# A change to a kernel

A Trainium2 kernel in raw Bass. Each change is traced through the code before it is run; then its result is given, and at the end why.

## The inputs

The reference program's inputs, by name, type and shape:

~~~text
x: float32 [8, 112, 256]
ctx_512: float32 [8, 375, 128]
L0_attn_Wih_q: float32 [1024, 256]
L0_attn_Whh_q: float32 [1024, 256]
L0_attn_b_q: float32 [1024]
L0_attn_Wih_k: float32 [1024, 256]
L0_attn_Whh_k: float32 [1024, 256]
L0_attn_b_k: float32 [1024]
L0_attn_Wq1: float32 [64, 256]
L0_attn_bq1: float32 [64]
L0_attn_Wq2: float32 [1024, 64]
L0_attn_bq2: float32 [1024]
L0_attn_Wk1: float32 [64, 256]
L0_attn_bk1: float32 [64]
L0_attn_Wk2: float32 [256, 64]
L0_attn_bk2: float32 [256]
L0_attn_Wv: float32 [256, 256]
L0_attn_bv: float32 [256]
L0_attn_Wo: float32 [256, 1024]
L0_xattn_Wq: float32 [256, 256]
L0_xattn_bq: float32 [256]
L0_xattn_Wk: float32 [128, 256]
L0_xattn_bk: float32 [256]
L0_xattn_Wv: float32 [128, 256]
L0_xattn_bv: float32 [256]
L0_ffn_w_gate: int32 [768, 256]
L0_ffn_w_up: int32 [768, 256]
L0_ffn_w_down: int32 [256, 768]
L1_attn_Wq: float32 [256, 256]
L1_attn_bq: float32 [256]
L1_attn_Wk: float32 [256, 256]
L1_attn_bk: float32 [256]
L1_attn_Wv: float32 [256, 256]
L1_attn_bv: float32 [256]
L1_attn_Wo: float32 [256, 256]
L1_attn_bo: float32 [256]
L1_xattn_Wq: float32 [256, 256]
L1_xattn_bq: float32 [256]
L1_xattn_Wk: float32 [128, 256]
L1_xattn_bk: float32 [256]
L1_xattn_Wv: float32 [128, 256]
L1_xattn_bv: float32 [256]
L1_xattn_Wo: float32 [256, 256]
L1_xattn_bo: float32 [256]
L1_ffn_gate_w: float32 [9, 256]
L1_ffn_dyn_gate_w: float32 [8, 128, 256]
L1_ffn_dyn_up_w: float32 [8, 128, 256]
L1_ffn_dyn_down_w: float32 [8, 256, 128]
L1_ffn_sh_gate_w: float32 [1, 512, 256]
L1_ffn_sh_up_w: float32 [1, 512, 256]
L1_ffn_sh_down_w: float32 [1, 256, 512]
L2_attn_Wq: float32 [256, 1024]
L2_attn_Wk: float32 [256, 512]
L2_attn_Wv: float32 [256, 512]
L2_attn_Wo: float32 [1024, 256]
L2_xattn_ln1_g: float32 [256]
L2_xattn_ln1_b: float32 [256]
L2_xattn_ln2_g: float32 [256]
L2_xattn_ln2_b: float32 [256]
L2_xattn_a1_wq: float32 [16, 256, 32]
L2_xattn_a1_wk: float32 [16, 256, 32]
L2_xattn_a1_wv: float32 [16, 256, 32]
L2_xattn_a1_li1_w: float32 [512, 256]
L2_xattn_a1_li1_b: float32 [256]
L2_xattn_a1_lnx_g: float32 [256]
L2_xattn_a1_lnx_b: float32 [256]
L2_xattn_a1_lny_g: float32 [256]
L2_xattn_a1_lny_b: float32 [256]
L2_xattn_a1_ln3_g: float32 [256]
L2_xattn_a1_ln3_b: float32 [256]
L2_xattn_a1_li2_w: float32 [256, 1024]
L2_xattn_a1_li2_b: float32 [1024]
L2_xattn_a1_li3_w: float32 [1024, 256]
L2_xattn_a1_li3_b: float32 [256]
L2_xattn_a2_wq: float32 [16, 256, 32]
L2_xattn_a2_wk: float32 [16, 128, 32]
L2_xattn_a2_wv: float32 [16, 128, 32]
L2_xattn_a2_li1_w: float32 [512, 256]
L2_xattn_a2_li1_b: float32 [256]
L2_xattn_a2_lnx_g: float32 [256]
L2_xattn_a2_lnx_b: float32 [256]
L2_xattn_a2_lny_g: float32 [128]
L2_xattn_a2_lny_b: float32 [128]
L2_xattn_a2_ln3_g: float32 [256]
L2_xattn_a2_ln3_b: float32 [256]
L2_xattn_a2_li2_w: float32 [256, 1024]
L2_xattn_a2_li2_b: float32 [1024]
L2_xattn_a2_li3_w: float32 [1024, 256]
L2_xattn_a2_li3_b: float32 [256]
L2_ffn_w1_w: float32 [1024, 256]
L2_ffn_w1_s: float32 [1024]
L2_ffn_w2_w: float32 [1024, 256]
L2_ffn_w2_s: float32 [1024]
L2_ffn_h1_w: float32 [1024, 1024]
L2_ffn_h1_s: float32 [1024]
L2_ffn_h2_w: float32 [1024, 1024]
L2_ffn_h2_s: float32 [1024]
L2_ffn_w3_w: float32 [256, 1024]
L2_ffn_w3_s: float32 [256]
L3_attn_Wp: float32 [256, 40]
L3_attn_bp: float32 [40]
L3_attn_Wv: float32 [256, 256]
L3_attn_Wo: float32 [256, 256]
L3_xattn_Wq: float32 [256, 256]
L3_xattn_Wkv: float32 [512, 128]
L3_xattn_Wo: float32 [256, 256]
L3_ffn_gate_w: float32 [1024, 256]
L3_ffn_up_w: float32 [1024, 256]
L3_ffn_down_w: float32 [256, 1024]
L3_ffn_s_in: float32 [1]
L3_ffn_s_in_down: float32 [1]
~~~

## The kernel

This version passes the check below. Parts that the changes do not touch are left out, as marked.

~~~python
import numpy as np
import concourse.bass as bass
import concourse.mybir as mybir
from concourse.alu_op_type import AluOpType as ALU
F32 = mybir.dt.float32
BF16 = mybir.dt.bfloat16
I32 = mybir.dt.int32
ACT = mybir.ActivationFunctionType
AX = mybir.AxisListType.X
P = 128
B, S, D = 8, 112, 256
T = B * S
KD = D // P
CK, CD = 375, 128
CC = 3
CR = CK // CC
HALF = B // 2
HT = HALF * S
EPS = 1e-5
MASKED = -1e30
CHUNKS = [(c * CR, CR) for c in range(CC)]
class Signal:
    def __init__(self, nc, stack, name, step=1):
        self.sem = stack.enter_context(nc.semaphore(name))
        self.step, self.sent, self.base = step, 0, 0
    def up(self):
        self.sent += self.step
        return self.sem, self.step
    def __call__(self, n):
        return self.sem, self.base + n * self.step
    def now(self):
        return self.sem, self.sent
    def count(self):
        return (self.sent - self.base) // self.step
class Signals:
    def __init__(self, nc, stack):
        self.every = []
        def new(name):
            self.every.append(Signal(nc, stack, name))
            return self.every[-1]
        self.stage_done = new("stage_done")
        self.vstep = new("vstep")
        self.gstep = new("gstep")
        self.astep = new("astep")
        self.stat_ready = new("stat_ready")
        self.rstd_ready = new("rstd_ready")
# ... lines 47 to 52 stand in the diff
        self.k_full = new("k_full")
        self.k_ready = new("k_ready")
        self.v_full = new("v_full")
        self.v_ready = new("v_ready")
        self.sc_full = new("sc_full")
        self.masked = new("masked")
        self.nmax_ready = new("nmax_ready")
        self.exp_done = new("exp_done")
        self.divided = new("divided")
        self.pt_full = new("pt_full")
        self.pt_ready = new("pt_ready")
        self.pt_v = new("pt_v")
        self.pt_a = new("pt_a")
        self.val_full = new("val_full")
        self.own_ready = new("own_ready")
        self.o_ready = new("o_ready")
        self.oT_full = new("oT_full")
        self.oT_ready = new("oT_ready")
        self.y_full = new("y_full")
        self.y_read = new("y_read")
        self.x_ready = new("x_ready")
        self.x3_ready = new("x3_ready")
        self.x3T_full = new("x3T_full")
        self.x3T_ready = new("x3T_ready")
        self.xm_ready = new("xm_ready")
        self.hid_full = new("hid_full")
        self.hid_ready = new("hid_ready")
        self.near_full = new("near_full")
        self.near_ready = new("near_ready")
        self.rot_ready = new("rot_ready")
        self.up_full = new("up_full")
        self.silu_ready = new("silu_ready")
        self.h_ready = new("h_ready")
        self.down_full = new("down_full")
        self.gates_full = new("gates_full")
        self.gates_sum = new("gates_sum")
        self.gates_in = new("gates_in")
        self.act_sig = new("act_sig")
        self.act_tanh = new("act_tanh")
        self.cell_ready = new("cell_ready")
        self.tc_ready = new("tc_ready")
        self.h_parts = new("h_parts")
        self.h_kept = new("h_kept")
        self.whh_a = new("whh_a")
        self.whh_g = new("whh_g")
        self.route_in = new("route_in")
        self.route_out = new("route_out")
        self.count_full = new("count_full")
        self.rows_ready = new("rows_ready")
        self.sel_ready = new("sel_ready")
        self.diff_ready = new("diff_ready")
        self.exps_ready = new("exps_ready")
        self.shared_u = new("shared_u")
        self.shared_h = new("shared_h")
        self.acc_ready = new("acc_ready")
        self.ctx_stat = new("ctx_stat")
        self.ctx_rstd = new("ctx_rstd")
        self.cn_ready = new("cn_ready")
        self.cT_full = new("cT_full")
        self.cT_ready = new("cT_ready")
        self.path_full = new("path_full")
        self.path_ready = new("path_ready")
        self.feat_ready = new("feat_ready")
        self.feat_full = new("feat_full")
        self.masked_g = new("masked_g")
        self.wq_ready = new("wq_ready")
        self.tp16_full = new("tp16_full")
        self.tp16_done = new("tp16_done")
        self.quant_ready = new("quant_ready")
        self.fn_ready = new("fn_ready")
        self.fT_full = new("fT_full")
        self.fT_ready = new("fT_ready")
        self.h_hi = new("h_hi")
        self.h_mid = new("h_mid")
        self.xw_in = new("xw_in")
        self.whh_scaled = new("whh_scaled")
        self.zeroed = new("zeroed")
        self.share_ready = new("share_ready")
        self.sums_ready = new("sums_ready")
        self.last_ready = new("last_ready")
# ... lines 133 to 147 left out
        self.mem, self.start, self.at, self.end = mem, start, start, start + words
# ... lines 149 to 175 left out
        self.nc, self.stack, self.ins, self.layouts, self.out = nc, stack, ins, layouts, out
# ... lines 177 to 180 left out
        ps = stack.enter_context(nc.psum_tensor("banks", [P, 8, 512], F32))
        self.mem, self.banks = mem, ps
        self.bank = lambda n, parts=P, cols=512: ps[0:parts, n, 0:cols]
# ... lines 184 to 190 left out
        self.A = Region(mem, whole.at, 22528)
# ... lines 192 to 206 left out
        self.at = {}
# ... lines 208 to 226 left out
        self.at[key] = n
# ... lines 228 to 260 left out
    SP, PE, A, V, G = nc.sync, nc.tensor, nc.scalar, nc.vector, nc.gpsimd
# ... lines 262 to 279 left out
def norm_half_rows(k, half, src, xn, before):
# ... lines 281 to 290 left out
    if before:
        V.wait_ge(*s.xT_full(2 * before))
# ... lines 293 to 295 left out
def norm_half_turned(k, xT, before, first=0):
    s, V = k.s, k.nc.vector
    for j in range(HALF // 2):
        V.wait_ge(*s.xT_full(2 * before + j + 1))
        V.tensor_copy(xT[:, :, 2 * j:2 * j + 2, :], k.bank(first + j, P, 2 * KD * S).rearrange(
            "p (j k s) -> p k j s", j=2, k=KD)).then_inc(*s.xT_ready.up())
# ... lines 302 to 314 left out
        ins = G.tensor_tensor(k.ahead, k.ahead, rows[0:S, n, :], op)
# ... lines 316 to 326 left out
def norm_half_pe(k, xn, before, first=0):
    s, PE = k.s, k.nc.tensor
    for j in range(HALF):
        if j % 2 == 0:
            k.fill(first + j // 2, s.xT_ready(2 * before + j // 2 + 1))
# ... lines 332 to 335 left out
        if j % 2:
            ins.then_inc(*s.xT_full.up())
class Attention:
# ... lines 339 to 424 left out
    def pe(self):
# ... lines 426 to 429 left out
        for step, b, i in self.order():
# ... lines 431 to 495 left out
            elif step == "xT":
# ... lines 497 to 499 left out
                bank = k.next_bank(("xT", b), s.xT_ready(b + 1))
                for t in range(KD):
                    ins = k.tp(k.bank(bank, P, KD * S)[:, t * S:(t + 1) * S], xn[:, t * P:(t + 1) * P])
                ins.then_inc(*s.xT_full.up())
            elif step == "q":
                PE.wait_ge(*s.xT_ready(b + 1))
# ... lines 506 to 531 left out
    def wait_keys(self, b):
        self.nc.tensor.wait_ge(*self.s.xT_ready(b + 1))
    def key_source(self):
        return [self.xT[:, j, :] for j in range(KD)]
    def act(self):
        k, s, A = self.k, self.s, self.nc.scalar
        H, Q, G, C, nk = self.H, self.Q, self.G, self.C, self.nk
        self.act_begin()
        for step, b, i in self.order():
            u = self.bufs[b % 2]
            if step == "scores" and self.wide:
# ... lines 543 to 546 left out
                A.activation(self.P_both[gi % 2][:, n % Q, :], k.bank((b * H + n) % 3, S, nk), ACT.Exp,
                             bias=u["nmax"][:, n:n + 1], scale=1.0,
                             accum_out=u["total"][:, n:n + 1]).then_inc(*s.exp_done.up())
            elif step == "weigh":
# ... lines 551 to 558 left out
                for h in range(Q):
                    A.activation(P_sb[:, h, :], src[:, h, :], ACT.Exp, bias=u["nmax"][:, n + h:n + h + 1], scale=1.0,
# ... lines 561 to 568 left out
            elif step == "k":
# ... lines 570 to 574 left out
                else:
                    for t in range(n):
                        ins = A.activation(kT[:, t0 + t, :], bk[:, t * nk:(t + 1) * nk], ACT.Identity,
                                           bias=self.k_bias[:, t0 + t:t0 + t + 1], scale=1.0)
                    ins.then_inc(*s.k_ready.up())
            else:
                self.act_more(step, b, i, u)
    def act_more(self, step, b, i, u):
        pass
    def dve(self):
# ... lines 585 to 587 left out
        for step, b, i in self.order():
# ... lines 589 to 609 left out
            elif step == "turn" and i[1] != 1:
                (g, c), gi = i, b * G + i[0]
                rows, PT_sb = self.chunks[c][1], self.PT_both[gi % 2]
                pt = k.bank(4 + c if self.wide else 4 + g % 2, rows, Q * S)
# ... lines 614 to 616 left out
                if self.keepT is not None:
                    V.tensor_tensor(PT_sb[0:rows, c, :].rearrange("p (h s) -> p h s", h=Q),
                                    pt.rearrange("p (h s) -> p h s", h=Q),
                                    self.keepT[0:rows, :].unsqueeze(1).broadcast_to([rows, Q, S]),
                                    ALU.mult).then_inc(*s.pt_v.up())
                else:
                    V.tensor_copy(PT_sb[0:rows, c, :], pt).then_inc(*s.pt_v.up())
# ... lines 624 to 677 left out
            elif step == "xT":
                V.wait_ge(*s.xT_full(b + 1))
# ... lines 680 to 694 left out
    def dve_query(self, b, u, ps):
# ... lines 696 to 699 left out
        if self.q_bias is None:
            V.tensor_scalar(q, ps, self.scale, None, ALU.mult).then_inc(*s.q_ready.up())
        else:
            V.scalar_tensor_tensor(out=q, in0=ps, scalar=self.scale,
# ... lines 704 to 731 left out
    def dve_turned(self, pt):
        self.nc.vector.tensor_copy(self.xT, pt).then_inc(*self.s.xT_ready.up())
# ... lines 734 to 737 left out
        for step, b, i in self.order():
# ... lines 739 to 756 left out
class Tiled(Attention):
# ... lines 758 to 760 left out
    def __init__(self, k):
        super().__init__(k)
# ... lines 763 to 780 left out
        for at, (b, g) in enumerate(groups):
# ... lines 782 to 809 left out
    def pe_more(self, step, b, i, u):
# ... lines 811 to 863 left out
        else:
            super().pe_more(step, b, i, u)
    def act_weigh(self, u, b, i, r):
        gi, n = 4 * b + i, self.head(i, r)
        self.nc.scalar.activation(self.P_both[gi % 2][:, r, :], self.k.bank(r, S, CK), ACT.Exp,
                                  bias=u["nmax"][:, 4 * i + r:4 * i + r + 1], scale=1.0,
                                  accum_out=u["total"][:, n:n + 1]).then_inc(*self.s.exp_done.up())
    def act_more(self, step, b, i, u):
        k, s, A = self.k, self.s, self.nc.scalar
        if step == "low":
            gi = 4 * b + i
            A.wait_ge(*s.nmax_ready(2 * gi + 1))
            if gi >= 2:
                A.wait_ge(*s.pt_full(CC * (gi - 1)))
            self.act_weigh(u, b, i, 0)
            self.act_weigh(u, b, i, 1)
        elif step == "high":
            A.wait_ge(*s.nmax_ready(2 * (4 * b + i) + 2))
            self.act_weigh(u, b, i, 2)
            self.act_weigh(u, b, i, 3)
        elif step == "turn4" and i[1] == 0:
            (g, c), gi = i, 4 * b + i[0]
            A.wait_ge(*s.pt_full(CC * gi + c + 1))
            if gi >= 2:
                A.wait_ge(*s.val_full(gi - 1))
            A.copy(self.PT_both[gi % 2][0:CR, c, :],
                   k.bank(k.at["turn", gi, c], CR, 4 * S)).then_inc(*s.pt_a.up())
        elif step == "inverse":
            A.wait_ge(*s.r_full(b + 1))
            if b:
                A.wait_ge(*s.oT_ready(b))
            A.copy(self.R.rearrange("p t s -> p (t s)"),
                   k.bank(k.at["inverse", b], P, self.tiles * S)).then_inc(*s.r_ready.up())
        else:
            super().act_more(step, b, i, u)
    def dve_more(self, step, b, i, u):
# ... lines 900 to 931 left out
        else:
            super().dve_more(step, b, i, u)
    def pool_more(self, step, b, i, u):
# ... lines 935 to 944 left out
        else:
            super().pool_more(step, b, i, u)
# ... lines 947 to 949 left out
    def dve_parity(self):
# ... lines 951 to 953 left out
        V.tensor_scalar(self.parity, self.parity, self.scale, None, ALU.mult).then_inc(*s.vstep.up())
# ... lines 955 to 960 left out
    def dve_query(self, b, u, ps):
        s, V = self.s, self.nc.vector
        if not self.par:
            return super().dve_query(b, u, ps)
# ... lines 965 to 972 left out
    def dve_value(self, u, i, rows, bk):
        s, V = self.s, self.nc.vector
        if not self.par:
            return super().dve_value(u, i, rows, bk)
# ... lines 977 to 996 left out
class TiledSelf(Tiled):
    nk = S
    keep = None
    def __init__(self, k):
        super().__init__(k)
# ... lines 1002 to 1038 left out
    def pe_more(self, step, b, i, u):
# ... lines 1040 to 1075 left out
        else:
            super().pe_more(step, b, i, u)
    def act_more(self, step, b, i, u):
        k, s, A = self.k, self.s, self.nc.scalar
        if step == "inverse":
            pass
        elif step == "weights":
            A.wait_ge(*s.nmax_ready(4 * b + i + 1))
            if b:
                A.wait_ge(*s.pt_full(4 * (b - 1) + i + 1))
            for g in range(4):
                n = self.head(g, i)
                A.activation(self.P_all[:, i, g, :], k.bank(i, S, 4 * S)[:, g * S:(g + 1) * S], ACT.Exp,
                             bias=u["nmax"][:, 4 * i + g:4 * i + g + 1], scale=1.0,
                             accum_out=u["total"][:, n:n + 1]).then_inc(*s.exp_done.up())
        elif step == "turned":
            if i:
                A.wait_ge(*s.pt_full(4 * b + i + 1))
                if b:
                    A.wait_ge(*s.val_full(b))
                A.copy(self.PT_all[:, i, :], k.bank(4 + i % 2, S, 4 * S)).then_inc(*s.pt_a.up())
        else:
            super().act_more(step, b, i, u)
    def dve_more(self, step, b, i, u):
# ... lines 1100 to 1123 left out
        else:
            super().dve_more(step, b, i, u)
    def pool_more(self, step, b, i, u):
# ... lines 1127 to 1131 left out
        else:
            super().pool_more(step, b, i, u)
DEPTH = 5
class Recurrence:
    GT = 8
    def __init__(self, k):
# ... lines 1138 to 1140 left out
        self.bias = k.load("l0a_bias", k.biases)
# ... lines 1142 to 1158 left out
        at = lambda first, n: flat[:, first - 3 * n * B:first + n * B].rearrange("p (s c) -> p s c", s=4)
# ... lines 1160 to 1166 left out
    def pe(self):
# ... lines 1168 to 1170 left out
        for half in range(2):
            PE.wait_ge(*s.xT_ready(2 * half + 2))
# ... lines 1173 to 1208 left out
    def act(self):
        k, s, A = self.k, self.s, self.nc.scalar
        A.wait_ge(*k.landed["l0a_whh"].now())
        for l in range(2):
            for at, n, scale in ((0, 4, 0.25), (4, 2, 0.5), (6, 2, 0.25)):
                blocks = self.raw[:, l, :, at * P:(at + n) * P]
                ins = A.activation(blocks, blocks, ACT.Copy, scale=scale)
# ... lines 1216 to 1225 left out
        for t in range(S):
            for l in range(2):
# ... lines 1228 to 1236 left out
                A.activation(self.tc[:, l], self.gates[:, l, 0], ACT.Tanh, scale=0.5).then_inc(*s.tc_ready.up())
# ... lines 1238 to 1265 left out
    def dve(self):
# ... lines 1267 to 1273 left out
        for half in range(2):
            for n in range(2 * GT):
# ... lines 1276 to 1279 left out
                V.tensor_scalar(dst, k.bank(at % 4, P, HT).rearrange("p (b t) -> p b t", b=HALF),
                                self.bias["b_lstm"][:, n:n + 1], 1.0 if g in (4, 5) else 0.5, ALU.add,
# ... lines 1282 to 1315 left out
class Causal(Attention):
# ... lines 1317 to 1322 left out
        self.P = [take(2, 4, S, parts=S) for _ in range(2)]
# ... lines 1324 to 1330 left out
        for step, b, i in self.order():
# ... lines 1332 to 1355 left out
    def act(self):
        k, s, A = self.k, self.s, self.nc.scalar
        for step, b, i in self.order():
            n = self.units * b + i
            if step == "exp":
                for h in range(2):
# ... lines 1362 to 1364 left out
                    for j in range(4):
                        at, weights = 4 * h + j, self.P[n % 2][:, h, j, :]
                        A.activation(weights, weights, ACT.Exp,
                                     bias=self.nmax[n % 2][:, at:at + 1], scale=1.0,
                                     accum_out=self.total[n % 2][:, at:at + 1]).then_inc(*s.exp_done.up())
            else:
                self.act_more(step, b, i)
# ... lines 1372 to 1374 left out
        for step, b, i in self.order():
# ... lines 1376 to 1404 left out
        for step, b, i in self.order():
# ... lines 1406 to 1416 left out
class L0Attn(Causal):
# ... lines 1418 to 1422 left out
    def __init__(self, k, lstm):
        super().__init__(k)
        self.w, self.bias, self.hs = lstm.w, lstm.bias, lstm.hs
# ... lines 1426 to 1484 left out
    def act_more(self, step, b, i):
        k, s, A = self.k, self.s, self.nc.scalar
        if step == "values":
            n = 2 * b + i
            A.wait_ge(*s.val_full(n + 1))
            if b >= 2:
                A.wait_ge(*s.y_full(b - 1))
            A.copy(self.oT[b % 2][:, 4 * i:4 * i + 4, :].rearrange("p t s -> p (t s)"),
                   k.bank(6 + n % 2, P, 4 * S)).then_inc(*s.oT_ready.up())
    def dve_begin(self):
        s, V = self.s, self.nc.vector
        V.tensor_scalar(self.bq2s, self.bias["bq2"], 0.125, None, ALU.mult).then_inc(*s.vstep.up())
        V.wait_ge(*s.vstep.now())
    def dve_more(self, step, b, i):
        k, s, V = self.k, self.s, self.nc.vector
        if step == "hid":
# ... lines 1501 to 1503 left out
            V.tensor_scalar(self.r1[:, i, :], k.bank(k.at["hid", b, i], P, S),
                            self.bias[("bq1", "bk1")[i]], 0.0, ALU.add, ALU.max).then_inc(*s.hid_ready.up())
# ... lines 1506 to 1514 left out
        elif step == "keys":
# ... lines 1516 to 1518 left out
            for h in range(2):
                V.tensor_tensor(self.kT[b % 2][:, 2 * h:2 * h + 2, :],
                                k.bank(k.at["keys", b, h], P, 2 * S).rearrange("p (t s) -> p t s", t=2),
                                self.bias["bk2"][:, 2 * h:2 * h + 2].unsqueeze(2).broadcast_to([P, 2, S]),
                                ALU.add).then_inc(*s.k_ready.up())
        elif step == "v":
# ... lines 1525 to 1527 left out
            V.tensor_tensor(self.v[b % 3], k.bank(k.at["v", b], S, D), self.bias["bv"][0:S, :],
# ... lines 1529 to 1536 left out
class CrossL0(Attention):
# ... lines 1538 to 1544 left out
        self.xn, self.xT, self.ctx = take(D, parts=S), two(KD, S), [take(CK) for _ in range(3)]
        self.q, self.kT, self.v = two(KD, S), two(KD, CK), [take(CC, D) for _ in range(3)]
        self.P, self.PT = two(CK, parts=S), take(CC, S)
# ... lines 1548 to 1570 left out
    def pe(self):
# ... lines 1572 to 1574 left out
        for step, b in self.order():
            xT, ctx = self.xT[b % 2], self.ctx[b % 3]
            if step == "xT":
                PE.wait_ge(*s.xn_ready(b + 1))
                bank = k.next_bank(("xT", b), s.xT_ready(b + 1))
                for t in range(KD):
                    ins = k.tp(k.bank(bank, P, KD * S)[:, t * S:(t + 1) * S], self.xn[:, t * P:(t + 1) * P])
                ins.then_inc(*s.xT_full.up())
# ... lines 1583 to 1594 left out
            elif step == "q":
                PE.wait_ge(*s.xT_ready(b + 1))
# ... lines 1597 to 1627 left out
    def act(self):
        k, s, A = self.k, self.s, self.nc.scalar
        A.wait_ge(*k.landed["l0x"].now())
        for step, b in self.order():
            if step == "xT":
                A.wait_ge(*s.xT_full(b + 1))
                if b >= 2:
                    A.wait_ge(*s.q_full(b - 1))
                A.copy(self.xT[b % 2].rearrange("p j s -> p (j s)"),
                       k.bank(k.at["xT", b], P, KD * S)).then_inc(*s.xT_ready.up())
# ... lines 1638 to 1641 left out
            elif step == "convert":
                A.wait_ge(*k.landed["l0f"].now())
                A.activation(*self.conversions[b], ACT.Copy, scale=1.0 / 127.0)
            elif step == "keys":
                if b >= 2:
                    A.wait_ge(*s.sc_full(b - 1))
                for t in range(KD):
                    A.wait_ge(*s.k_full(KD * b + t + 1))
                    A.activation(self.kT[b % 2][:, t, :], k.bank(k.at["keys", b, t], P, CK), ACT.Identity,
                                 bias=self.w["bk"][:, t:t + 1], scale=1.0).then_inc(*s.k_ready.up())
            elif step == "sc":
# ... lines 1653 to 1656 left out
                A.activation(self.P[b % 2], k.bank(b % 2, S, CK), ACT.Exp, bias=self.nmax[b % 2], scale=1.0,
                             accum_out=self.total[b % 2]).then_inc(*s.exp_done.up())
    def dve(self):
        k, s, V, w = self.k, self.s, self.nc.vector, self.w
        V.wait_ge(*k.landed["l0x"].now())
        for step, b in self.order():
            if step == "stats":
                self.dve_stats(k.x[:, b, :])
            elif step == "xn":
                if b:
                    V.wait_ge(*s.xT_full(b))
# ... lines 1668 to 1715 left out
        for step, b in self.order():
# ... lines 1717 to 1729 left out
class Cross(Tiled):
    hd = 16
    scale, k_pieces, qm = 0.25, KD, None
# ... lines 1733 to 1739 left out
    def __init__(self, k, pack):
        super().__init__(k)
# ... lines 1742 to 1744 left out
        self.xn, self.xT, self.ctx = take(D, parts=S), take(KD, S), take(2, CK)
# ... lines 1746 to 1765 left out
    def wait_keys(self, b):
        self.batch = b
        self.nc.tensor.wait_ge(*(self.k.ctx(b) if b else self.k.first_landed.now()))
    def key_source(self):
        return [self.ctx[:, self.batch % 2, :] if self.batch else self.k.first_ctx[:, 0:CK]]
class CrossL3(Cross):
    def __init__(self, k):
        super().__init__(k, "l3x")
        self.row_stats = Region(k.mem, k.small.at + 112, 16).take(16, parts=S)
    def order(self):
        for step in super().order():
# ... lines 1777 to 1782 left out
    def dve_more(self, step, b, i, u):
# ... lines 1784 to 1789 left out
        else:
            super().dve_more(step, b, i, u)
    def pool_more(self, step, b, i, u):
# ... lines 1793 to 1795 left out
        else:
            super().pool_more(step, b, i, u)
class L1Attn(TiledSelf):
    hd = 16
    scale, k_pieces, key_step, share, near, qm = 0.25, 1, 2, 0.6, True, None
# ... lines 1801 to 1806 left out
    def __init__(self, k):
        super().__init__(k)
        w = self.w = k.packs["l1a"]
        take = buffers(k.work, k.extra, k.extra_b)
        self.xn, self.xT = take(D, parts=S), take(KD, S)
# ... lines 1812 to 1825 left out
    def pe_more(self, step, b, i, u):
# ... lines 1827 to 1835 left out
        else:
            super().pe_more(step, b, i, u)
    def act_more(self, step, b, i, u):
        k, s, A = self.k, self.s, self.nc.scalar
        if step == "near":
            A.wait_ge(*s.near_full(b + 1))
            A.copy(u["near"].rearrange("p t s -> p (t s)"),
                   k.bank(k.at["near", b], P, KD * S)).then_inc(*s.near_ready.up())
        else:
            super().act_more(step, b, i, u)
    def pool_more(self, step, b, i, u):
# ... lines 1847 to 1851 left out
        else:
            super().pool_more(step, b, i, u)
class L2Attn(Causal):
# ... lines 1855 to 1857 left out
    def __init__(self, k):
        super().__init__(k)
        w = self.w = k.packs["l2a"]
        take = buffers(k.work, k.extra)
        self.xn, self.xT = take(D, parts=S), [take(KD, S) for _ in range(2)]
# ... lines 1863 to 1888 left out
    def pe_more(self, step, b, i):
        k, s, PE = self.k, self.s, self.nc.tensor
        xT = self.xT[b % 2]
        if step == "xT":
# ... lines 1893 to 1895 left out
            bank = k.next_bank(("xT", b), s.xT_ready(b + 1))
            for t in range(KD):
                ins = k.tp(k.bank(bank, P, KD * S)[:, t * S:(t + 1) * S], xn[:, t * P:(t + 1) * P])
            ins.then_inc(*s.xT_full.up())
        elif step == "rot":
            ww, c0 = ((self.w["wq"], 0), (self.w["wq"], 4), (self.w["wk"], 0))[i]
            PE.wait_ge(*s.xT_ready(b + 1))
# ... lines 1903 to 1908 left out
        elif step == "v":
            PE.wait_ge(*s.xT_ready(b + 1))
# ... lines 1911 to 1923 left out
    def act_more(self, step, b, i):
        k, s, A = self.k, self.s, self.nc.scalar
        if step == "turn":
            for h in range(2):
                A.wait_ge(*s.pt_full(2 * b + h + 1))
                if b:
                    A.wait_ge(*s.val_full(2 * (b - 1) + h + 1))
                self.copy_turned(A.copy, b, h).then_inc(*s.pt_ready.up())
        elif step == "values":
            for h in range(2):
                A.wait_ge(*s.val_full(2 * b + h + 1))
                if b:
                    A.wait_ge(*s.y_full(b))
                A.copy(self.oT[b % 2][:, 4 * h:4 * h + 4, :].rearrange("p t s -> p (t s)"),
                       k.bank(6 + h, P, 4 * S)).then_inc(*s.oT_ready.up())
        elif step == "v":
            A.wait_ge(*s.v_full(b + 1))
            if b >= 3:
                A.wait_ge(*s.val_full(2 * (b - 2)))
            A.copy(self.v[b % 3], k.bank(k.at["v", b], S, self.KV * P)).then_inc(*s.v_ready.up())
        elif step == "xT":
            A.wait_ge(*s.xT_full(b + 1))
            if b >= 2:
                A.wait_ge(*s.v_full(b - 1))
            A.copy(self.xT[b % 2].rearrange("p j s -> p (j s)"),
                   k.bank(k.at["xT", b], P, KD * S)).then_inc(*s.xT_ready.up())
    def dve_more(self, step, b, i):
# ... lines 1951 to 1959 left out
        elif step == "xn":
            if b:
                V.wait_ge(*s.xT_full(b))
# ... lines 1963 to 1978 left out
    def pool_more(self, step, b, i):
# ... lines 1980 to 1982 left out
        elif step == "ahead" and i == 1:
            G.wait_ge(*k.landed["l2x_rows"].now())
            G.wait_ge(*s.xT_full(1))
# ... lines 1986 to 1994 left out
class L2Block(Attention):
    H, hd = 16, 32
    scale, qm = float(np.float32(32) ** np.float32(-0.5)), None
# ... lines 1998 to 2014 left out
    def pe_more(self, step, b, i, u):
# ... lines 2016 to 2022 left out
        else:
            super().pe_more(step, b, i, u)
    def base(self, b):
        return self.xms[b % 3] if b else self.k.ahead
    def dve_stats(self, src):
        if src is not self.xo:
            self.nc.vector.wait_ge(*self.s.xm_ready(self.s.xl_ready.count()))
        super().dve_stats(src)
    def dve_finish(self, b, u, y):
        s, V = self.s, self.nc.vector
        V.wait_ge(*s.sh_ready(b + 1))
        if b:
            V.wait_ge(*s.x_ready(b))
        V.tensor_tensor(self.xo, y, self.shifted[b % 3], ALU.add).then_inc(*s.y_read.up())
        V.wait_ge(*s.y_read.now())
    def dve_scaled(self, dst, pt, gain, shift):
        V = self.nc.vector
        for j in range(KD):
            ins = V.tensor_scalar(dst[:, j, :], pt[:, j, :], self.f[:, gain + j:gain + j + 1],
                                  self.f[:, shift + j:shift + j + 1], ALU.mult, ALU.add)
        return ins
    def dve_more(self, step, b, i, u):
        k, s, V = self.k, self.s, self.nc.vector
        if step == "ln":
            self.dve_stats(self.entering(b))
        elif step == "xm" and b:
            if b >= 3:
                V.wait_ge(*s.x_ready(b - 2))
            self.dve_norm(self.entering(b), self.base(b)).then_inc(*s.xl_ready.up())
        elif step == "stats3":
            self.dve_stats(self.xo)
        elif step == "xn3":
            self.dve_norm(self.xo, self.xl).then_inc(*s.x3_ready.up())
        elif step == "xT3":
            V.wait_ge(*s.x3T_full(b + 1))
            pt = k.bank(k.at["xT3", b], P, KD * S).rearrange("p (k s) -> p k s", k=KD)
            self.dve_scaled(k.xnT[:, :, b, :], pt, self.ln3, self.ln3 + 2).then_inc(*s.x3T_ready.up())
        else:
            super().dve_more(step, b, i, u)
    def act_more(self, step, b, i, u):
        k, s, A = self.k, self.s, self.nc.scalar
        if step == "v" and i in self.v_by_act:
            rows, F = self.chunks[i][1], self.w_v.shape[2]
            A.wait_ge(*s.v_full(self.C * b + i + 1))
            A.copy(u["v"][0:rows, i, :], k.bank(k.at["v", b, i], rows, F)).then_inc(*s.v_ready.up())
        else:
            super().act_more(step, b, i, u)
    def dve_value(self, u, i, rows, bk):
        if i not in self.v_by_act:
            super().dve_value(u, i, rows, bk)
    def pool_more(self, step, b, i, u):
        s, G = self.s, self.nc.gpsimd
        if step == "xm":
            xm = self.base(b)
            if b:
                G.wait_ge(*s.xl_ready(b))
                G.tensor_tensor(xm, xm, self.row(self.ln), ALU.mult).then_inc(*s.gstep.up())
                G.wait_ge(*s.gstep.now())
                G.tensor_tensor(xm, xm, self.row(self.ln + 1), ALU.add).then_inc(*s.xm_ready.up())
                G.wait_ge(*s.xm_ready(b))
            G.tensor_tensor(self.shifted[b % 3], xm, self.row(self.lib), ALU.add).then_inc(*s.sh_ready.up())
        elif step == "y":
            G.wait_ge(*s.y_read(b + 1))
            G.tensor_tensor(self.k.acc[:, b, :], self.xo, self.base(b), ALU.add).then_inc(*s.x_ready.up())
        else:
            super().pool_more(step, b, i, u)
class L2Block1(L2Block, TiledSelf):
    k_pieces, key_step, v_by_act = 1, 4, (0,)
    lib, ln, ln3 = 4, 0, 8
    prologue = (("ln", 0, 1), ("xT", 0), ("xm", 0), ("xm", 0, 1), ("k", 0), ("q", 0), ("stats", 0, 1), ("xn", 0, 1))
    second = (("v", 0, 0), ("xT", 0, 1))
    plan = ((("k", 0, 1), ("xn3", 0, -1), ("ln", 0, 2)), (("q", 0, 1), ("xm", 0, 2)),
            (("v", 0, 1), ("xT3", 0, -1), ("stats", 0, 2)), (("xn", 0, 2),), (("xT", 0, 2), ("y", 0, 0), ("stats3", 0, 0)))
    tail = (("xn3", 0), ("xT3", 0))
    def __init__(self, k):
        self.keep = k.upper
        super().__init__(k)
        take = buffers(k.work, k.a_hi)
        k.acc = take(B, D, parts=S)
        k.after_acc = k.work.start + B * D
        self.xn, self.xT, self.yT, self.xo = take(D, parts=S), take(KD, S), take(KD, S), take(D, parts=S)
        self.oT, self.xl = take(4, S), take(D, parts=S)
        self.xms, self.shifted = [take(D, parts=S) for _ in range(3)], [take(D, parts=S) for _ in range(3)]
        self.take_self(take, [dict(q=take(4, S), kT=take(4, S), v=take(1, 512, parts=S)) for _ in range(2)])
        self.close_buffers(k, take)
        w = self.w
        self.w_q, self.w_k, self.w_v, self.w_out = w["a1_wq"], w["a1_wk"], w["a1_wv"], w["a1_li1"]
    def sp(self):
        fetch_first(self.k, "ctxN")
    def entering(self, b):
# ... lines 2113 to 2121 stand in the diff
    prologue = (("cstat", 0), ("cn", 0), ("xm", 0), ("xT", 0), ("q", 0), ("cT", 0), ("k", 0), ("k", 1))
    second = (("k", 2, 0), ("v", 0, 0), ("v", 1, 0), ("ln", 0, 1), ("xm", 0, 1), ("stats", 0, 1), ("xn", 0, 1))
    plan = ((("inverse", 0, -1), ("xT", 0, 1), ("cstat", 0, 1), ("v", 2, 0), ("cn", 0, 1)),
            (("k", 3, 0), ("ln", 0, 2), ("cT", 0, 1), ("y", 0, -1), ("xm", 0, 2)),
            (("q", 0, 1), ("k", 0, 1), ("stats3", 0, -1), ("k", 1, 1)),
            (("k", 2, 1), ("xn3", 0, -1), ("v", 0, 1), ("stats", 0, 2), ("xT3", 0, -1), ("v", 1, 1), ("xn", 0, 2)))
    epilogue = (("y", 0), ("stats3", 0), ("xn3", 0), ("xT3", 0))
    def __init__(self, k):
        super().__init__(k)
        take = buffers(Region(k.mem, k.after_acc, k.work.end - k.after_acc), k.a_hi, Region(k.mem, k.Bm.start, 8192))
        self.xn, self.xT, self.xo, self.xl = take(D, parts=S), take(KD, S), take(D, parts=S), take(D, parts=S)
        self.oT, self.ctx = take(4, S), take(CC, P)
        self.cn, self.cT, self.xms = take(CC, P), take(CK), [take(D, parts=S) for _ in range(3)]
        self.shifted = [take(D, parts=S) for _ in range(3)]
        self.take_tiled(take, [dict(q=take(4, S), kT=take(4, CK), v=take(CC, 512)) for _ in range(2)])
        self.cst = take(CC, 12)
        self.close_buffers(k, take)
        w = self.w
        self.w_q, self.w_k, self.w_v, self.w_out = w["a2_wq"], w["a2_wk"], w["a2_wv"], w["a2_li1"]
    def entering(self, b):
        return self.k.acc[:, b, :]
    def sp(self):
        k, s, SP = self.k, self.s, self.nc.sync
        for b in range(1, B):
            if b > 1:
                SP.wait_ge(*s.cn_ready(b))
            SP.dma_start(self.ctx[0:CR].rearrange("p c n -> p (c n)"), k.ins["ctxN"][b]).then_inc(*k.ctx.up())
    def rows_of(self, b):
        return self.ctx if b else self.k.first_ctx.rearrange("p (c n) -> p c n", c=CC)
    def dve_turned(self, pt):
        self.dve_scaled(self.xT, pt, 12, 14).then_inc(*self.s.xT_ready.up())
    def wait_keys(self, b):
        self.nc.tensor.wait_ge(*self.s.cT_ready(b + 1))
    def key_source(self):
        return [self.cT]
    def pe_more(self, step, b, i, u):
        k, s, PE = self.k, self.s, self.nc.tensor
        if step == "cT":
            PE.wait_ge(*s.cn_ready(b + 1))
            bank = k.next_bank(("cT", b), s.cT_ready(b + 1))
            for c in range(CC):
                ins = k.tp(k.bank(bank, P, CK)[:, c * CR:(c + 1) * CR], self.cn[0:CR, c, :])
            ins.then_inc(*s.cT_full.up())
        else:
            super().pe_more(step, b, i, u)
    def dve_more(self, step, b, i, u):
        k, s, V, cst, ctx = self.k, self.s, self.nc.vector, self.cst, self.rows_of(b)
        if step == "cstat":
            V.wait_ge(*(k.ctx(b) if b else k.first_landed.now()))
            for c in range(CC):
                ins = V.bn_stats(cst[0:CR, c, 0:6], ctx[0:CR, c, :])
            ins.then_inc(*s.vstep.up())
            V.wait_ge(*s.vstep.now())
            V.memset(cst[0:CR, 0, 10:11], 0.0)
            for c in range(CC):
                ins = V.bn_aggr(cst[0:CR, c, 6:8], cst[0:CR, c, 0:6])
            ins.then_inc(*s.vstep.up())
            V.wait_ge(*s.vstep.now())
            V.tensor_scalar(cst[0:CR, :, 8], cst[0:CR, :, 7], EPS, None, ALU.add).then_inc(*s.ctx_stat.up())
        elif step == "cT":
            V.wait_ge(*s.cT_full(b + 1))
            V.tensor_scalar(self.cT, k.bank(k.at["cT", b], P, CK), self.f[:, 20:21], self.f[:, 21:22],
                            ALU.mult, ALU.add).then_inc(*s.cT_ready.up())
        else:
            super().dve_more(step, b, i, u)
    def pool_more(self, step, b, i, u):
        s, G, cst = self.s, self.nc.gpsimd, self.cst
        if step == "cstat":
            G.wait_ge(*s.ctx_stat(b + 1))
            G.tensor_tensor(cst[0:CR, :, 9], cst[0:CR, :, 8], self.k.minus_half[0:CR, :].broadcast_to([CR, CC]),
                            ALU.pow).then_inc(*s.ctx_rstd.up())
        elif step == "cn":
            G.wait_ge(*s.ctx_rstd(b + 1))
            if b:
                G.wait_ge(*s.cT_full(b))
            for c in range(CC):
                ins = G.tensor_scalar(self.cn[0:CR, c, :], self.rows_of(b)[0:CR, c, :], cst[0:CR, c, 6:7], cst[0:CR, c, 9:10],
                                      ALU.subtract, ALU.mult)
            ins.then_inc(*s.cn_ready.up())
        else:
            super().pool_more(step, b, i, u)
class L3Attn(Attention):
# ... lines 2204 to 2211 left out
        self.xT = [take(KD, S) for _ in range(2)]
# ... lines 2213 to 2227 left out
    def pe(self):
# ... lines 2229 to 2231 left out
        for step, b in self.order():
            i = b % 2
            if step == "xT":
# ... lines 2235 to 2237 left out
                bank = k.next_bank(("xT", b), s.xT_ready(b + 1))
                for t in range(KD):
                    ins = k.tp(k.bank(bank, P, KD * S)[:, t * S:(t + 1) * S], xn[:, t * P:(t + 1) * P])
                ins.then_inc(*s.xT_full.up())
            elif step == "paths":
                PE.wait_ge(*s.xT_ready(b + 1))
# ... lines 2244 to 2290 left out
    def act(self):
        k, s, A = self.k, self.s, self.nc.scalar
        A.wait_ge(*k.landed["l3a"].now())
        for step, b in self.order():
            i = b % 2
            if step == "xT":
                A.wait_ge(*s.xT_full(b + 1))
                if b >= 2:
                    A.wait_ge(*s.v_full(b - 1))
                A.copy(self.xT[i].rearrange("p j s -> p (j s)"),
                       k.bank(k.at["xT", b], P, KD * S)).then_inc(*s.xT_ready.up())
            elif step == "paths":
# ... lines 2303 to 2305 left out
                A.activation(self.t[i].rearrange("p e h -> p (e h)"), k.bank(k.at["paths", b], S, self.H * DEPTH),
                             ACT.Tanh, bias=0.0, scale=0.5).then_inc(*s.path_ready.up())
            elif step == "feats":
# ... lines 2309 to 2313 left out
                A.activation(self.q[i].rearrange("p t s -> p (t s)"), bk, ACT.Copy, bias=0.0,
                             scale=self.w["coef"][:, 0:1]).then_inc(*s.q_ready.up())
            elif step == "scores":
# ... lines 2317 to 2319 left out
                A.activation(self.PT[i].rearrange("p r t s -> p r (t s)"), k.banks[0:S, 0:4, 0:KD * S], ACT.Exp,
                             bias=0.0, scale=1.0).then_inc(*s.exp_done.up())
    def dve(self):
        k, s, V = self.k, self.s, self.nc.vector
        for step, b in self.order():
# ... lines 2325 to 2327 left out
            elif step == "xn":
                if b >= 2:
                    V.wait_ge(*s.xT_full(b - 1))
# ... lines 2331 to 2360 left out
        for step, b in self.order():
# ... lines 2362 to 2382 left out
class Gated:
# ... lines 2384 to 2386 left out
    def gated_pe(self, i, xT, wg, wu):
        k, s, PE, n = self.k, self.s, self.nc.tensor, self.tiles
        flat = [xT[:, j].rearrange("p b s -> p (b s)") for j in range(KD)]
        if i:
            PE.wait_ge(*s.xT_ready(2))
# ... lines 2392 to 2399 left out
    def gated_act(self, i, scale=None):
        k, s, A, n = self.k, self.s, self.nc.scalar, self.tiles
        for t in range(n):
# ... lines 2403 to 2406 left out
            if scale is None:
                A.activation(self.g_sb[:, t % 2, :], k.bank(bk, P, HT), ACT.Silu).then_inc(*s.silu_ready.up())
            else:
                A.activation(self.g_sb[:, t % 2, :], k.bank(bk, P, HT), ACT.Silu,
                             scale=scale[:, t:t + 1]).then_inc(*s.silu_ready.up())
    def gated_dve(self, i, h, scale=None):
        k, s, V, n = self.k, self.s, self.nc.vector, self.tiles
        for t in range(n):
            bk, at = self.HALF_BANKS[t % 3], n * i + t
            V.wait_ge(*s.silu_ready(at + 1))
            if scale is None:
                V.tensor_tensor(h[:, t, :], self.g_sb[:, t % 2, :], k.bank(bk + 1, P, HT),
                                ALU.mult).then_inc(*s.h_ready.up())
            else:
                V.scalar_tensor_tensor(out=h[:, t, :], in0=k.bank(bk + 1, P, HT), scalar=scale[:, t:t + 1],
# ... lines 2422 to 2425 left out
        at = HALF * i + j
# ... lines 2427 to 2429 left out
class L0Ffn(Gated):
    tiles = 6
    def __init__(self, k):
        super().__init__(k)
# ... lines 2434 to 2492 left out
        self.tell(self.after().scalar_tensor_tensor(out=out, in0=a, scalar=scalar, in1=b, op0=op0, op1=op1), signal)
# ... lines 2494 to 2499 left out
class L1Ffn:
# ... lines 2501 to 2562 left out
    def pe_router(self, i):
        k, s, PE, E = self.k, self.s, self.nc.tensor, self.E
        norm_half_pe(k, self.xn, i)
        PE.wait_ge(*s.xT_ready(2 * i + 2))
# ... lines 2567 to 2591 left out
        s, A, E = self.s, self.nc.scalar, self.E
# ... lines 2593 to 2612 left out
        k, s, A, bank = self.k, self.s, self.nc.scalar, (2, 4)[n % 2]
# ... lines 2614 to 2723 left out
class GeluBlock:
# ... lines 2725 to 2753 left out
    def act(self):
        k, s, A = self.k, self.s, self.nc.scalar
        for i in range(2):
            if i:
                A.wait_ge(*s.down_full(HALF))
            for t in range(8):
                A.wait_ge(*s.up_full(8 * i + t + 1))
                A.activation(self.h[:, t, :], k.bank(t % 4, P, HT), ACT.Gelu, bias=self.b2[:, t:t + 1],
                             scale=1.0).then_inc(*s.h_ready.up())
# ... lines 2763 to 2780 left out
class L2Ffn(Gated):
    tiles = 8
    def __init__(self, k):
        super().__init__(k)
# ... lines 2785 to 2829 left out
    def act(self):
        k, s, A = self.k, self.s, self.nc.scalar
        A.wait_ge(*k.landed["l2f_scales"].now())
        for i in range(2):
            self.gated_act(i, self.sc["s1"])
            for n, (dst, sc) in enumerate(((self.h2, self.sc["h1s"]), (self.h1, self.sc["h2s"]))):
                for t in range(8):
                    A.wait_ge(*s.hid_full(16 * i + 8 * n + t + 1))
                    A.activation(dst[:, t, :], k.bank(self.dense_bank(t), P, HT), ACT.Gelu,
                                 scale=sc[:, t:t + 1]).then_inc(*s.hid_ready.up())
# ... lines 2840 to 2877 left out
def norm_row(k, b, st, after, signal, into=None, src=None):
# ... lines 2879 to 2971 left out
    def bank(self, n, name):
        it = self.tiles[name]
        return self.k.banks[:, 6 + n % 2, :].bitcast(BF16)[:, 0:it * P].rearrange("p (n r) -> p n r", n=it)
# ... lines 2975 to 2987 left out
        k, s, A = self.k, self.s, self.nc.scalar
# ... lines 2989 to 2992 left out
class L3Ffn:
# ... lines 2994 to 3005 left out
        self.xT = four_bit_rows(k)
# ... lines 3007 to 3010 left out
    def order(self):
# ... lines 3012 to 3025 left out
        for p in range(HALF):
            last = p == HALF - 1
            yield "scale", p
# ... lines 3029 to 3065 left out
    def dve(self):
# ... lines 3067 to 3069 left out
        for step, i in self.order():
# ... lines 3071 to 3089 left out
            elif step == "scale":
# ... lines 3091 to 3125 left out
    def pe(self):
        k, s, PE, wT = self.k, self.s, self.nc.tensor, self.wT
        PE.wait_ge(*s.wq_ready(1))
        for step, i in self.order():
            if step == "gate":
                half, j0 = divmod(i, HALF)
                PE.wait_ge(*s.xT_ready(half + 1))
# ... lines 3133 to 3138 left out
            elif step == "turn":
                kind, b = self.UNITS[i]
                if kind == "rows":
                    self.pe_turn(i, s.xT_ready(b + 1))
# ... lines 3143 to 3156 left out
    def act(self):
        k, s, A = self.k, self.s, self.nc.scalar
        A.wait_ge(*s.wq_ready(1))
        A.activation(self.sg[:, 0:1], self.minus, ACT.Silu)
        for step, i in self.order():
            if step == "powers":
                t = self.half(self.t, i)
                A.wait_ge(*s.pow_ready(i + 1))
                A.activation(t, t, ACT.Relu, bias=self.minus, scale=ROUND).then_inc(*s.step_ready.up())
            elif step == "gate":
# ... lines 3167 to 3169 left out
                A.activation(self.sg.rearrange("p (h n) -> p h n", h=2), k.banks[0:S, 0:2, :], ACT.Silu,
                             scale=self.inv[0:S, 0:1]).then_inc(*s.silu_ready.up())
            elif step == "turn":
                kind, b = self.UNITS[i]
                A.wait_ge(*s.tp16_full(i + 1))
                if kind == "rows":
                    A.copy(self.xT[:, b].rearrange("p k (b s) -> p b k s", b=HALF),
                           self.turned(4 + i % 2).rearrange("p (b k) s -> p b k s", b=HALF)).then_inc(*s.xT_ready.up())
# ... lines 3178 to 3294 left out
    both = lambda n: np.stack([inout(gates(f(f"L0_attn_{n}_q")).T), inout(gates(f(f"L0_attn_{n}_k")).T)], 1)
# ... lines 3296 to 3385 left out
    ins = {k: nc.dram_tensor(f"in_{k}", a.shape, mybir.dt.from_np(a.dtype), kind="ExternalInput").ap()
           for k, a in arrays.items()}
# ... lines 3388 to 3391 left out
~~~

## The check

Each version is built for the chip and then run in the instruction-level simulator with its race detector on. The run must end, and the outputs must be finite and agree with the reference within bounds. A version can fail by a data race, a semaphore race, a deadlock, NaN or inf, wrong values, a read of memory that it has not written, or a refusal by the build. The simulator fills memory that was never written with NaN and refuses most reads of bytes that still belong to an earlier tile.

## Change 1, to the kernel above

~~~diff
--- before.py
+++ after.py
@@ -47,6 +47,7 @@
         self.xn_ready = new("xn_ready")
         self.xT_full = new("xT_full")
         self.xT_ready = new("xT_ready")
+        self.yT_ready = new("yT_ready")
         self.q_full = new("q_full")
         self.q_ready = new("q_ready")
         self.qm_ready = new("qm_ready")
@@ -2113,9 +2114,22 @@
         return self.k.x[:, b, :]
     def key_source(self):
         return [self.yT[:, j, :] for j in range(KD)]
+    def wait_keys(self, b):
+        self.nc.tensor.wait_ge(*self.s.xT_ready(b + 1))
+        self.nc.tensor.wait_ge(*self.s.yT_ready(b + 1))
     def dve_turned(self, pt):
-        self.dve_scaled(self.xT, pt, 0, 2)
-        self.dve_scaled(self.yT, pt, 4, 6).then_inc(*self.s.xT_ready.up())
+        self.dve_scaled(self.xT, pt, 0, 2).then_inc(*self.s.xT_ready.up())
+    def act_more(self, step, b, i, u):
+        k, s, A = self.k, self.s, self.nc.scalar
+        if step == "xT":
+            A.wait_ge(*s.xT_full(b + 1))
+            pt = k.bank(k.at["xT", b], P, KD * S).rearrange("p (k s) -> p k s", k=KD)
+            for j in range(KD):
+                ins = A.activation(self.yT[:, j, :], pt[:, j, :], ACT.Identity, bias=self.f[:, 6 + j:7 + j],
+                                   scale=self.f[:, 4 + j:5 + j])
+            ins.then_inc(*s.yT_ready.up())
+        else:
+            super().act_more(step, b, i, u)
 class L2Block2(L2Block, Tiled):
     k_pieces, v_by_act = 4, (0, 1, 2)
     lib, ln, ln3 = 6, 2, 16
~~~

### Trace

1. The diff, hunk by hunk.
 - Signals gains `yT_ready`, one more semaphore with step 1.
 - `L2Block1.wait_keys` is new: TensorE waits for `xT_ready(b + 1)` and then `yT_ready(b + 1)`.
 - `dve_turned` keeps only the scaling into `self.xT`, with gain columns 0..1 and shift columns 2..3, and raises `xT_ready`.
 - `act_more` is new: at step `xT`, ScalarE waits for `xT_full(b + 1)`, reads `k.bank(k.at["xT", b], P, KD * S)`, writes `self.yT` with gain columns 4..5 and shift columns 6..7, and raises `yT_ready`.

2. The new signal: is it counted consistently? ScalarE raises it once per batch, on the second of the KD = 2 activations. Batch 0 brings it to 1, batch 4 to 5, batch 7 to 8. `wait_keys(0)` wants base + 1 and `wait_keys(7)` wants base + 8. Only one engine increments it. `new` appends it to `every` like the others. The counts agree.

3. Does the step reach the new method? `Attention.act` ends its chain with `else: self.act_more(step, b, i, u)`, and the printed branches do not name `xT`. `L2Block1.act_more` is first in line, and other steps go on through `super()`. L2Block2 derives from `L2Block, Tiled`, so it never runs this code and keeps its own `wait_keys`. Dispatch holds on the printed lines.

4. Operands. `pt[:, j, :]` is an fp32 PSUM view of 128 partitions by 112, and `self.yT[:, j, :]` has the same shape in SBUF. Bias `self.f[:, 6 + j:7 + j]` gives columns 6 and 7; scale `self.f[:, 4 + j:5 + j]` gives columns 4 and 5. The old call `dve_scaled(self.yT, pt, 4, 6)` used `gain + j` = 4, 5 and `shift + j` = 6, 7 with mult then add. ScalarE computes func(scale * in + bias), so Identity gives the same affine map. ScalarE may read PSUM and write SBUF. The values match apart from rounding.

5. Who wrote `self.f` before ScalarE reads it? The landing wait for this pack on ScalarE would stand in `act_begin` or another left-out line. This point stays undecided and carries no weight.

6. Can the new write of `yT` overtake a reader? Key matmuls of batch b read `key_source()` = `yT`. For batch 1, ScalarE waits for `xT_full(2)`, raised by the last transpose of batch 1. The plan places `("k", 0, 1)` in its first group and the next `("xT", 0, 2)` in its last group, and the prologue has `("k", 0)` before the second list's `("xT", 0, 1)`. The Trainium skill's TensorE page states that matmuls start and complete in program order, so `xT_full(2)` implies that the keys of batch 0 are finished. The same argument covers batch 7 against batch 6.

7. Do readers of `yT` wait for its writer? The override adds `yT_ready(b + 1)` before the keys. Queries use `xT` and wait for `xT_ready(b + 1)`, still raised by the writer of `xT`. The two KD slices of `yT` come from one ScalarE queue, which is strict FIFO, with the increment on the last. Data into the keys is ordered.

8. Can the waits close a cycle? The new ScalarE step depends on PE transposes placed at the same position of `order()`. The PE keys come later and depend on that ScalarE step. Batch 0 goes xT, then k; batch 1 has xT in `second`, then k in the first plan group. Dependencies run forward in the printed orders, so no cycle appears.

9. Can the PSUM bank be reused before ScalarE has read it? The claim is `k.next_bank(("xT", b), s.xT_ready(b + 1))`, and that release signal is now raised by VectorE alone. Before the change one VectorE queue did both reads, and the signal stood on the second. Now `xT_ready` can reach 1 while ScalarE still reads columns 0..223. The next claimant that waits on this release is protected only if TensorE has already passed a wait that covers ScalarE's reads, such as `yT_ready`. In batch 0 the keys pass that wait before the queries claim a bank, so a short rotation could be covered. The rotation in `next_bank` is left out, and so is the bank of the PE output step around the last plan group. The release itself no longer covers one of the two readers; whether an overwrite follows is undecided here.

10. Are the two reads of the bank ordered against each other? VectorE runs `elif step == "xT": V.wait_ge(*s.xT_full(b + 1))` and then `dve_turned`, whose instructions read `pt[:, 0, :]` and `pt[:, 1, :]`. ScalarE runs `A.wait_ge(*s.xT_full(b + 1))` and reads the same two slices. For batch 0 both are released by `xT_full` = 1, for batch 4 by 5, for batch 7 by 8. Neither side waits for the other: VectorE never waits for `yT_ready` here, and ScalarE never waits for `xT_ready`.

11. Does it matter that both are reads? All 128 partitions, so all four quadrants, of one 2 KiB bank are touched; 224 fp32 columns are 896 bytes, so both slices share the bank. The Trainium skill's PSUM page says that two different engines on one bank and quadrant at once raise PSUM_COLLISION, ScalarE read against VectorE read included, and that the reads mostly return wrong data. The hardware does not stall either engine.

12. Could timing keep them apart? Two small ops per engine start from the same increment on otherwise independent queues. An engine that is late might miss the window in some batch, but no semaphore makes that so, over eight batches. Another printed pair splits by bank: `gated_act` reads `bk` while `gated_dve` reads `bk + 1`.

13. Weighing. Arithmetic, dispatch, counts and the `yT` hazards close. Two faults remain: the unordered ScalarE and VectorE reads of one PSUM bank, present in every batch, and the narrowed bank release of step 9, which is only possible. The first is met at batch 0 of L2Block1. The forecast is a PSUM bank conflict reported as a data race; the doubt is whether the detector counts read against read.

Verdict before the run: it fails with a data race (chance of passing: 22 in 100).

### Result

The version failed with a data race.

~~~text
PsumBankConflict: PSUM bank conflict (core 0): DVE READ(banks) and the earlier Activation READ(banks) both use PSUM bank 6, partitions 0-31, and nothing orders them: the earlier instruction is Activation instruction #1833 and engine DVE is only synchronized with Activation instructions through #1831.
Prior Instruction I-28043 : ACT Activation out=[dt.float32@memory_set+48940:[[53100, 128], [1, 112]]] in=[dt.float32@banks_set+3184:[[4096, 128], [1, 112]], dt.float32@memory_set+6855:[[53100, 128], [1, 1]], dt.float32@memory_set+6853:[[53100, 128], [1, 1]], 0] func=ActivationFunctionType.Identity  update:S[yT_ready]++1
Current Instruction I-28364 : DVE TensorScalarPtr wait:S[xT_full]>=43 out=[dt.float32@memory_set+48604:[[53100, 128], [1, 112]]] in=[dt.float32@banks_set+3072:[[4096, 128], [1, 112]], dt.float32@memory_set+6848:[[53100, 128], [1, 1]], dt.float32@memory_set+6850:[[53100, 128], [1, 1]]] op0=AluOpType.mult reverse0=False op1=AluOpType.add reverse1=False apply_transpose=False is_tensor_scalar_addr=False is_scalar_tensor_tensor=False is_tensor_tensor_scan=False negate_second_output=False 
~~~

## Trying a fix

Steps 10 and 11 found it: DVE I-28364, waiting only for xT_full >= 43, meets Activation I-28043 (#1833) in bank 6, synchronized only through #1831. VectorE must follow yT_ready, so xT_ready also covers both reads in step 9's release; the reverse order would not.

~~~diff
--- before.py
+++ after.py
@@ -2119,4 +2119,5 @@
         self.nc.tensor.wait_ge(*self.s.yT_ready(b + 1))
     def dve_turned(self, pt):
+        self.nc.vector.wait_ge(*self.s.yT_ready(self.s.xT_ready.count() + 1))
         self.dve_scaled(self.xT, pt, 0, 2).then_inc(*self.s.xT_ready.up())
     def act_more(self, step, b, i, u):
~~~

Before batch b's increment xT_ready.count() is b, so VectorE waits for yT_ready(b + 1), raised by ScalarE's second read. The reads no longer meet, and next_bank's release covers both. The count rests on both signals sharing the stage's base handling, which is likely. A cycle needs ScalarE to wait earlier for later VectorE work; the printed orders suggest none. Whether f has landed before ScalarE reads it is a smaller risk. Chance of passing: 87 in 100.

The patched version passed the check.

The run confirms that VectorE's wait on `yT_ready` ends the conflict, in the simulator and not on a chip. The patch cures the fault and keeps `yT` on ScalarE. It gives up the overlap of the two reads, and queries now wait for ScalarE too. "VectorE must follow yT_ready" is too strong for the conflict alone: either order separates the reads; only the release of `next_bank` favours this one. The forecast guessed at left-out base handling.

## Why change 1 failed

The deciding rule is in the message and in the Trainium skill's PSUM page: two engines may not use one bank and quadrant at once, reads against reads and disjoint columns included. On a chip, an overlap of the reads raises PSUM_COLLISION, and colliding reads mostly return wrong data. Before the change, `dve_turned` did both scalings on VectorE, so its one queue kept the reads apart.

The trace in hindsight. The forecast before the run was right, and by the reported cause; steps 10 and 11 decided it. The result settles the doubt of step 13: the detector does count two reads.

Step 5 left the landing of `self.f` on ScalarE open. The patched version keeps the same operands and passed, which shows no race there in the simulator.

Step 9's narrowed release was never reported by a run. The patched version closes it as well: `next_bank` still gets `xT_ready`, and that increment now follows the reads of both engines. Whether the bank would otherwise have been overwritten too early rests on left-out lines and stays unsettled.

To carry over. When half of a PSUM evacuation moves from VectorE to ScalarE, check that semaphores order the two engines' accesses, reads included, wherever they use the same bank and quadrant; a shared wait on the producer does not, even for disjoint columns. Check too that whatever releases the bank follows the reads of both engines.
